# A change to a kernel

A Trainium2 kernel in Tile for eight cores. Each change is traced through the code before it is run; then its result is given, and at the end why.

## The inputs

From the reference program:

~~~python
kernel_name = 'mk_decoder_preln_d1_seqx_r4_aaf2dd'
~~~

The reference program's inputs, by name, type and shape, before any split over the cores:

~~~text
x: bfloat16 [4, 512, 512]
ctx_2048: bfloat16 [4, 512, 512]
L0_attn_W_qkv: bfloat16 [512, 1536]
L0_attn_W_out: bfloat16 [512, 512]
L0_attn_b_out: bfloat16 [512]
L0_xattn_Wq: bfloat16 [512, 512]
L0_xattn_Wk: bfloat16 [512, 512]
L0_xattn_Wv: bfloat16 [512, 512]
L0_ffn_router_weight: bfloat16 [512, 64]
L0_ffn_gate_proj: bfloat16 [64, 512, 192]
L0_ffn_up_proj: bfloat16 [64, 512, 192]
L0_ffn_down_proj: bfloat16 [64, 192, 512]
~~~

## The kernel

This version passes the check below.

~~~python
import numpy as np
import ml_dtypes
import concourse.bass as bass
import concourse.tile as tile
from concourse import mybir
from concourse.libnrt import PhysicalAddress, logical_to_physical_core_id
from concourse.kernels.custom_comms.operand import get_peer_info
F32 = mybir.dt.float32
F16 = mybir.dt.float16
BF = mybir.dt.bfloat16
I32 = mybir.dt.int32
ALU = mybir.AluOpType
AF = mybir.ActivationFunctionType
AX = mybir.AxisListType
ALLC = ("core_a", "core_b", "hbm")
NEG = -60000.0
def input_shard_spec():
    return {
        "x": (("core_a", "core_b"), None, None),
        "ctx_2048": (("core_a", "core_b"), "hbm", None),
        "L0_ffn_gate_proj": (ALLC, None, None),
        "L0_ffn_up_proj": (ALLC, None, None),
        "L0_ffn_down_proj": (ALLC, None, None),
    }
def _consts():
    p = np.arange(128)
    inv = 1.0 / 10000.0 ** (np.arange(0, 32, 2, dtype=np.float64) / 32)
    ang = np.repeat(np.arange(512)[None, :] * inv[:, None], 2, axis=0)
    cos = np.tile(np.cos(ang), (4, 1))
    sin = np.tile(np.sin(ang), (4, 1))
    own = p[:, None] >= p[None, :]
    prev = p[None, :] >= p[:, None]
    full = np.where(np.concatenate([prev, own], 1), 0.0, NEG)
    first = np.where(np.concatenate([np.zeros_like(prev), own], 1), 0.0, NEG)
    half = np.zeros((2, 128, 1024), np.float16)
    for h in range(2):
        pos = np.concatenate([np.arange(128, 256), np.arange(h * 256, h * 256 + 256)])
        half[h, :, 0:384] = cos[:, pos]
        half[h, :, 384:768] = sin[:, pos]
        half[h, :, 768:1024] = full if h else first
    rot = np.zeros((128, 128))
    ev = np.arange(0, 128, 2)
    rot[ev + 1, ev] = -1.0
    rot[ev, ev + 1] = 1.0
    strict = (p[:, None] < p[None, :]) * 1.0
    iota = np.tile(np.arange(16.0)[None], (128, 1))
    c16 = np.concatenate([np.eye(128), rot, full, strict, np.ones((128, 128)), iota, iota * 16], 1).astype(np.float16)
    rep = np.stack([(p[None, :] // 16 == k) & (p[None, :] % 16 == np.arange(32)[:, None] % 16) for k in range(8)], 1)
    par = np.stack([((p // 16) % 2 == k) * 1.0 for k in range(2)], 1)
    tokv = (np.arange(16)[None, :] * 128 + p[:, None]) + 1.0
    dummy = 2049.0 + np.arange(2)[None, :] * 128 + p[:, None]
    diag = (p[:, None] // 16 == np.arange(2)[None, :]) * 1.0
    c32 = np.concatenate([par, tokv, dummy, diag], 1).astype(np.float32)
    return half, c16, c32, rep.reshape(32, 1024).astype(np.float16), np.eye(128).astype(ml_dtypes.bfloat16)
def kernel(tc: tile.TileContext, ins: dict, outs: list) -> None:
    nc = tc.nc
    groups = [list(range(8))]
    half_np, c16_np, c32_np, rep_np, ib_np = _consts()
    half_d = nc.inline_tensor(half_np, name="k_half")
    c16_d = nc.inline_tensor(c16_np, name="k_c16")
    c32_d = nc.inline_tensor(c32_np, name="k_c32")
    rep_d = nc.inline_tensor(rep_np, name="k_rep")
    ib_d = nc.inline_tensor(ib_np, name="k_ib")
    XA = nc.dram_tensor("xa_all", [2048, 512], F16)
    PCs = [nc.dram_tensor("pc_part%d" % i, [2304, 512], BF) for i in range(2)]
    x_d, ctx_d = ins["x"], ins["ctx_2048"]
    pid = nc.sync.partition_id()
    half = nc.sync.snap(pid % 2)
    with (
        tc.sbuf_pool(name="const", bufs=1) as C,
        tc.sbuf_pool(name="work", bufs=2) as W,
        tc.sbuf_pool(name="exps", bufs=6) as X,
        tc.psum_pool(name="psc", bufs=2) as PS,
        tc.psum_pool(name="pmm", bufs=2) as PM,
        tc.psum_pool(name="pav", bufs=1) as PA,
    ):
        nc.scalar.preload_act_table_set("natural_log_exp_and_others")
        xs = C.tile([128, 3, 512], BF, name="xs")
        nc.sync.dma_start(out=xs[:, 1:3, :], in_=x_d[0, bass.ds(half * 256, 256), :].rearrange("(t p) d -> p t d", p=128))
        nc.sync.dma_start(out=xs[:, 0, :], in_=x_d[0, 128:256, :])
        c16 = C.tile([128, c16_np.shape[1]], F16, name="c16")
        nc.scalar.dma_start(out=c16[:], in_=c16_d[:, :])
        wqkv = C.tile([128, 4, 1536], BF, name="slot_wqkv")
        wq_src = ins["L0_attn_W_qkv"][:, :].rearrange("(k p) f -> p k f", p=128)
        hc_t = C.tile([128, 1024], F16, name="hc_t")
        raw = C.tile([128, 4, 4, 512], BF, name="slot_raw")
        ctx = raw[:, 3, 0:2, :]
        wraw = {"Wk": raw[:, 0], "Wv": raw[:, 1], "Wq": raw[:, 2]}
        def load_qkv(i):
            nc.sync.dma_start(out=wqkv[:, :, i * 384:(i + 1) * 384], in_=wq_src[:, :, i * 384:(i + 1) * 384])
        ib = C.tile([128, 128], BF, name="ib")
        nc.gpsimd.dma_start(out=ib[:], in_=ib_d[:, :])
        load_qkv(0)
        nc.sync.dma_start(out=hc_t[:], in_=half_d[bass.ds(half, 1), :, :].rearrange("o p f -> (o p) f"))
        load_qkv(1)
        nc.sync.dma_start(out=ctx, in_=ctx_d[0, :, :].rearrange("(t p) d -> p t d", p=128))
        load_qkv(2)
        load_qkv(3)
        for nm in ("Wk", "Wv", "Wq"):
            nc.sync.dma_start(out=wraw[nm], in_=ins["L0_xattn_" + nm][:, :].rearrange("(t p) d -> p t d", p=128))
        bout = C.tile([128, 512], BF, name="bout")
        nc.gpsimd.dma_start(out=bout[:], in_=ins["L0_attn_b_out"][:].partition_broadcast(128))
        c32 = C.tile([128, c32_np.shape[1]], F32, name="c32")
        nc.gpsimd.dma_start(out=c32[:], in_=c32_d[:, :])
        rept = C.tile([32, 1024], F16, name="rept")
        nc.gpsimd.dma_start(out=rept[:], in_=rep_d[:, :])
        wout = C.tile([128, 4, 512], BF, name="wout")
        nc.sync.dma_start(out=wout[:], in_=ins["L0_attn_W_out"][:, :].rearrange("(t p) d -> p t d", p=128))
        wr = C.tile([128, 4, 64], BF, name="wr")
        nc.sync.dma_start(out=wr[:], in_=ins["L0_ffn_router_weight"][:, :].rearrange("(t p) d -> p t d", p=128))
        wg = C.tile([128, 8, 4, 192], BF, name="wg")
        for e in range(8):
            nc.sync.dma_start(out=wg[:, e], in_=ins["L0_ffn_gate_proj"][e].rearrange("(p k) i -> p k i", k=4))
        zt = C.tile([128, 512], BF, name="zt")
        nc.gpsimd.memset(zt[:], 0.0)
        nc.gpsimd.tensor_tensor(zt[:, 0:8], zt[:, 0:8], zt[:, 8:16], ALU.add)
        for P in PCs:
            nc.sync.dma_start(out=P[:, :].rearrange("(a p) d -> p a d", p=128), in_=zt[:].unsqueeze(1).to_broadcast([128, 18, 512]))
        idf = c16[:, 0:128]
        rotm = c16[:, 128:256]
        mask1 = c16[:, 256:512]
        strict = c16[:, 512:640]
        ones = c16[:, 640:768]
        iota = c16[:, 768:784]
        iota16 = c16[:, 784:800]
        parm = c32[:, 0:2]
        tokv = c32[:, 2:18]
        dummy = c32[:, 18:20]
        diag = c32[:, 20:22]
        epst = C.tile([128, 2], F32, name="epst")
        nc.vector.memset(epst[:, 0:1], 1e-5)
        nc.vector.memset(epst[:, 1:2], 1e-6)
        eps5 = epst[:, 0:1]
        eps6 = epst[:, 1:2]
        cosT = hc_t[:, 0:384]
        sinT = hc_t[:, 384:768]
        mask0 = hc_t[:, 768:1024]
        def rsqrt(dst, src, scale, eps):
            nc.scalar.activation(dst, src, AF.Ln, bias=eps, scale=scale)
            nc.scalar.activation(dst, dst, AF.Exp, scale=-0.5)
        def layernorm(dst, src):
            st = W.tile([128, 6], F32, name="ln_st")
            mv = W.tile([128, 2], F32, name="ln_mv")
            rs = W.tile([128, 1], F32, name="ln_rs")
            nc.vector.bn_stats(st[:], src)
            nc.vector.bn_aggr(mv[:], st[:])
            rsqrt(rs[:], mv[:, 1:2], 1.0, eps5)
            nc.vector.tensor_scalar(dst, src, mv[:, 0:1], rs[:], ALU.subtract, ALU.mult)
        xnT = C.tile([128, 4, 384], F16, name="xnT")
        for t in (1, 2, 0):
            xn = W.tile([128, 512], F16, name="xn")
            layernorm(xn[:], xs[:, t, :])
            pt = PM.tile([128, 4, 128], F16, name="mm")
            for k in range(4):
                nc.tensor.transpose(pt[:, k, :], xn[:, k * 128:(k + 1) * 128], idf)
            nc.vector.tensor_copy(xnT[:, :, t * 128:(t + 1) * 128], pt[:])
        xres = C.tile([128, 2, 512], F32, name="xres")
        for t in range(2):
            nc.gpsimd.tensor_tensor(xres[:, t, :], xs[:, 1 + t, :], bout[:], ALU.add)
        wv3 = wqkv[:].rearrange("p k (f c) -> p k f c", c=3)
        qkv_t = C.tile([128, 4144], F16, name="slot_qkv")
        qT = qkv_t[:, 0:1024].rearrange("p (h n) -> p h n", h=4)
        kT = qkv_t[:, 1024:2560].rearrange("p (h n) -> p h n", h=4)
        def qk_units(hcs, wide):
            for hc in hcs:
                for c, n0, dst in ((0, 128, qT), (1, 0, kT)):
                    n = 384 - n0
                    if wide:
                        both = PS.tile([128, 2, 512], F32, name="sc")
                        pq, pr = both[:, 0, 0:n], both[:, 1, 0:n]
                    else:
                        pq = PM.tile([128, n], F32, name="mm")[:]
                    for k in range(4):
                        nc.tensor.matmul(pq, lhsT=wv3[:, k, hc * 128:(hc + 1) * 128, c], rhs=xnT[:, k, n0:384], start=(k == 0), stop=(k == 3))
                    qs = W.tile([128, n], F16, name="rp_s%d" % c)
                    nc.scalar.copy(qs[:], pq)
                    if not wide:
                        pr = PA.tile([128, n], F32, name=("avs", "av")[c])[:]
                    nc.tensor.matmul(pr, lhsT=rotm, rhs=qs[:], start=True, stop=True)
                    t1 = W.tile([128, n], F16, name="rp_1%d" % c)
                    t2 = W.tile([128, n], F16, name="rp_2%d" % c)
                    nc.gpsimd.tensor_tensor(t1[:], qs[:], cosT[:, n0:384], ALU.mult)
                    nc.vector.tensor_tensor(t2[:], pr, sinT[:, n0:384], ALU.mult)
                    (nc.gpsimd if wide else nc.vector).tensor_tensor(dst[:, hc, :], t1[:], t2[:], ALU.add)
                    yield
        def v_units():
            for t in range(3):
                pv = PM.tile([128, 512], F32, name="mm")
                for k in range(4):
                    nc.tensor.matmul(pv[:], lhsT=xnT[:, k, t * 128:(t + 1) * 128], rhs=wv3[:, k, :, 2], start=(k == 0), stop=(k == 3))
                nc.scalar.copy(vS[:, t, :, 0:32], pv[:].rearrange("p (h d) -> p h d", d=32))
                yield
        vS = qkv_t[:, 2560:4144].rearrange("p (t h d) -> p t h d", t=3, d=33)
        nc.gpsimd.memset(vS[:, :, :, 32:33], 1.0)
        def load_wu():
            wu = C.tile([128, 8, 4, 192], BF, name="slot_wqkv")
            for e in range(8):
                nc.sync.dma_start(out=wu[:, e], in_=ins["L0_ffn_up_proj"][e].rearrange("(p k) i -> p k i", k=4))
            return wu
        def join_w(wu):
            wct = C.tile([128, 4144], BF, name="slot_qkv")
            wc = wct[:, 0:4096].rearrange("p (e k m) -> p e k m", e=8, k=4)
            nc.gpsimd.tensor_copy(wc[:, :, :, 0:64], wg[:, :, :, 128:192])
            nc.gpsimd.tensor_copy(wc[:, :, :, 64:128], wu[:, :, :, 128:192])
            return wc
        wT = C.tile([128, 4, 4, 512], BF, name="slot_wT")
        def transposed(src, idx):
            dst = wT[:, idx]
            for i2 in range(2):
                pt = PS.tile([128, 2, 4, 128], BF, name="sc")
                for ii in range(2):
                    for o in range(4):
                        i = i2 * 2 + ii
                        nc.tensor.transpose(pt[:, ii, o, :], src[:, o, i * 128:(i + 1) * 128], ib[:])
                (nc.scalar.copy if i2 else nc.vector.tensor_copy)(dst[:, i2 * 2:i2 * 2 + 2, :], pt[:].rearrange("p a o f -> p a (o f)"))
                yield
        os_ = [C.tile([128, 512], F16, name="sa_o%d" % b) for b in range(2)]
        def self_attention(qb):
            mask = mask1 if qb else mask0
            o = os_[qb]
            scale = 1.0 / np.sqrt(32.0)
            for hp in range(2):
                av = PA.tile([128, 8, 33], F32, name="avs")
                for g in range(4):
                    sc = PM.tile([128, 2, 256], F32, name="mm")
                    ms = W.tile([128, 2, 256], F32, name="sa_ms")
                    nm = W.tile([128, 2], F32, name="sa_nm")
                    pe = W.tile([128, 2, 256], F16, name="sa_p")
                    for hi in range(2):
                        hc = hp * 2 + hi
                        nc.tensor.matmul(sc[:, hi, :], lhsT=qT[32 * g:32 * g + 32, hc, qb * 128:qb * 128 + 128], rhs=kT[32 * g:32 * g + 32, hc, qb * 128:qb * 128 + 256], start=True, stop=True)
                    for hi in range(2):
                        nc.vector.tensor_tensor_reduce(out=ms[:, hi, :], in0=sc[:, hi, :], in1=mask, scale=-scale, scalar=3.0e38, op0=ALU.add, op1=ALU.min, accum_out=nm[:, hi:hi + 1])
                        nc.scalar.activation(pe[:, hi, :], ms[:, hi, :], AF.Exp, bias=nm[:, hi:hi + 1], scale=-1.0)
                    yield
                    pt = PA.tile([128, 4, 128], F16, name="av")
                    for j in range(4):
                        nc.tensor.transpose(pt[:, j, :], pe[:, j // 2, (j % 2) * 128:(j % 2) * 128 + 128], idf)
                    pT = W.tile([128, 4, 128], F16, name="sa_pT")
                    (nc.scalar.copy if qb and g % 2 else nc.vector.tensor_copy)(pT[:], pt[:])
                    for hi in range(2):
                        hh = hi * 4 + g
                        for b in range(2):
                            nc.tensor.matmul(av[:, hh, :], lhsT=pT[:, hi * 2 + b, :], rhs=vS[:, qb + b, hp * 8 + hh, :], start=(b == 0), stop=(b == 1))
                    yield
                rc = W.tile([128, 8, 1], F32, name="sa_rc")
                nc.vector.reciprocal(rc[:], av[:, :, 32:33])
                nc.vector.tensor_tensor(o[:, hp * 256:hp * 256 + 256].rearrange("p (h d) -> p h d", d=32), av[:, :, 0:32], rc[:].to_broadcast([128, 8, 32]), ALU.mult)
        def out_proj(qb, PP, tg):
            o = os_[qb]
            x1 = xres[:, qb, :]
            oT = W.tile([128, 4, 128], F16, name="sa_oT")
            for hp in range(2):
                pt = PP.tile([128, 2, 128], F16, name=tg)
                for k in range(2):
                    nc.tensor.transpose(pt[:, k, :], o[:, hp * 256 + k * 128:hp * 256 + (k + 1) * 128], idf)
                nc.vector.tensor_copy(oT[:, 2 * hp:2 * hp + 2, :], pt[:])
            pp = PP.tile([128, 512], F32, name=tg)
            for k in range(4):
                nc.tensor.matmul(pp[:], lhsT=oT[:, k, :], rhs=wout[:, k, :], start=(k == 0), stop=(k == 3))
            nc.vector.tensor_tensor(x1, pp[:], xres[:, qb, :], ALU.add)
            yield
        GUARD = {mybir.EngineType.SP, mybir.EngineType.PE, mybir.EngineType.Activation, mybir.EngineType.DVE}
        safe_q = [C.tile([128, 32], F16, name="safe_q%d" % b) for b in range(2)]
        n_safe = [None, None]
        def bounded(dst, ss, rs):
            t = W.tile([128, 32], F32, name="bd")
            nc.gpsimd.tensor_tensor(t[:], rs, rs, ALU.mult)
            nc.gpsimd.tensor_tensor(t[:], t[:], ss, ALU.mult)
            nc.gpsimd.tensor_scalar(dst[:], t[:], 17.0, None, ALU.is_le)
        def xq(qb, x1, qx, PP, tg):
            xn = W.tile([128, 512], F16, name="xn")
            layernorm(xn[:], x1)
            pt = PP.tile([128, 4, 128], F16, name=tg)
            for k in range(4):
                nc.tensor.transpose(pt[:, k, :], xn[:, k * 128:(k + 1) * 128], idf)
            xT = W.tile([128, 4, 128], F16, name="x2T")
            nc.vector.tensor_copy(xT[:], pt[:])
            yield
            nh = 1 if qb else 2
            w = 512 // nh
            pqs = [PP.tile([128, w], F32, name=tg) for i in range(nh)]
            for i in range(nh):
                for k in range(4):
                    nc.tensor.matmul(pqs[i][:], lhsT=xT[:, k, :], rhs=wqT[:, k, i * w:i * w + w], start=(k == 0), stop=(k == 3))
            yield
            sq = W.tile([128, nh, w], F32, name="sq")
            ss = W.tile([128, nh, w // 16], F32, name="xq_ss")
            rs = W.tile([128, nh, w // 16], F32, name="xq_rs")
            qh = W.tile([128, nh, w], F16, name="xq_h")
            for i in range(nh):
                pq3 = pqs[i][:].rearrange("p (h d) -> p h d", d=16)
                nc.scalar.activation(sq[:, i], pqs[i][:], AF.Square)
                nc.vector.tensor_reduce(ss[:, i], sq[:, i].rearrange("p (h d) -> p h d", d=16), axis=AX.X, op=ALU.add)
                rsqrt(rs[:, i], ss[:, i], 1.0 / 16, eps6)
                nc.vector.tensor_tensor(qh[:, i].rearrange("p (h d) -> p h d", d=16), pq3, rs[:, i].unsqueeze(2).to_broadcast([128, w // 16, 16]), ALU.mult)
                nk = 4 // nh
                ptt = PP.tile([128, nk, 128], F16, name=tg)
                pt = ptt[:]
                for k in range(nk):
                    nc.tensor.transpose(pt[:, k, :], qh[:, i, k * 128:(k + 1) * 128], idf)
                f0 = i * nk
                nc.vector.tensor_scalar(qx[:, f0:f0 + nk, 0, :], pt, parm[:, 0:1], None, ALU.mult)
                nc.scalar.mul(qx[:, f0:f0 + nk, 1, :], pt, parm[:, 1:2])
            bounded(safe_q[qb], ss[:].rearrange("p i h -> p (i h)"), rs[:].rearrange("p i h -> p (i h)"))
            yield
        KV = C.tile([128, 2, 2176], F16, name="KV")
        kx = [KV[:, i, 0:1024].rearrange("p (f c) -> p f c", f=4) for i in range(2)]
        vx = [KV[:, i, 1024:2112].rearrange("p (c h d) -> p c h d", c=2, d=17) for i in range(2)]
        nc.gpsimd.memset(vx[0][:, :, :, 16:17], 1.0)
        def link(arm, src, dst):
            base = arm.logical - arm.logical % 8
            return get_peer_info(*[PhysicalAddress.from_phys(logical_to_physical_core_id(base + i, arm.node_id_4), node_id=arm.node_id_4) for i in (src, dst)])
        ctxT = wT[:, 0]
        wkvT = [wT[:, 1], wT[:, 2]]
        wqT = wT[:, 3]
        def ctx_units():
            pt = PS.tile([128, 4, 2, 128], BF, name="sc")
            for i in range(4):
                for o in range(2):
                    nc.tensor.transpose(pt[:, i, o, :], ctx[:, o, i * 128:(i + 1) * 128], ib[:])
            nc.vector.tensor_copy(ctxT[:, :, 0:256], pt[:].rearrange("p i o f -> p i (o f)"))
            yield
            yield from transposed(wraw["Wk"], 1)
            yield from transposed(wraw["Wv"], 2)
            yield from transposed(wraw["Wq"], 3)
            for t in range(2):
                yield from ctx_tile(t)
            for arm in tc.SwitchCoreId([mybir.EngineType.Pool]):
                rank = arm.logical % 8
                to = link(arm, rank, rank ^ 1)
                assert bin(to.peer_dma_mask).count("1") == 16
                cc.remote_dma(KV[:, 1], KV[:, 0], remote_sem=s_kv, pid=to.peer_pid, routing_id=to.peer_routing_id, dma_engine_mask=to.peer_dma_mask)
            cc.wait_inc(s_kv, 16, acquire=[KV[:, 1]])
            yield
        def ctx_tile(t):
            kh = W.tile([128, 512], F16, name="kh")
            pk = PS.tile([128, 2, 512], F32, name="sc")
            for r in range(2):
                for k in range(4):
                    nc.tensor.matmul(pk[:, r], lhsT=ctxT[:, k, t * 128:(t + 1) * 128], rhs=wkvT[r][:, k, :], start=(k == 0), stop=(k == 3))
            pkv = pk[:].rearrange("p r (h d c) -> p (r h) d c", d=16, c=2)
            sqt = W.tile([128, 512], F32, name="sq")
            sq = sqt[:].rearrange("p (h d) -> p h d", d=16)
            nc.scalar.activation(sq, pkv[:, :, :, 0], AF.Square)
            ss = W.tile([128, 32], F32, name="kx_ss")
            nc.vector.tensor_reduce(ss[:], sq, axis=AX.X, op=ALU.add)
            rs = W.tile([128, 32], F32, name="kx_rs")
            rsqrt(rs[:], ss[:], 1.0 / 16, eps6)
            nc.vector.tensor_tensor(kh[:].rearrange("p (h d) -> p h d", d=16), pkv[:, :, :, 0], rs[:].unsqueeze(2).to_broadcast([128, 32, 16]), ALU.mult)
            bounded(KV[:, 0, 2112 + t * 32:2144 + t * 32], ss[:], rs[:])
            nc.scalar.copy(vx[0][:, t, :, 0:16], pkv[:, :, :, 1])
            yield
            pt = PS.tile([128, 4, 128], F16, name="sc")
            for k in range(4):
                nc.tensor.transpose(pt[:, k, :], kh[:, k * 128:(k + 1) * 128], idf)
            nc.vector.tensor_copy(kx[0][:, :, t * 128:(t + 1) * 128], pt[:])
            yield
        VD = nc.dram_tensor("v_bounce", [32, 512, 16], F16)
        def exact(qx, x1, x2):
            for i in range(2):
                for c in range(2):
                    k0 = i * 256 + c * 128
                    nc.sync.dma_start(out=VD[:, k0:k0 + 128, :].rearrange("h p d -> p h d"), in_=vx[i][:, c, :, 0:16])
            for h in range(32):
                f, g, par = h // 8, h // 2 % 4, h % 2
                cols = slice(16 * h, 16 * h + 16)
                vb = C.tile([128, 512, 16], F16, name="slot_raw")
                nc.sync.dma_start(out=vb[:], in_=VD[h, :, :].partition_broadcast(128))
                sc = PM.tile([128, 2, 256], F32, name="mm")
                nc.tensor.matmul(sc[:], lhsT=qx[32 * g:32 * g + 32, f, par, :], rhs=KV[32 * g:32 * g + 32, :, f * 256:f * 256 + 256], start=True, stop=True)
                nm = W.tile([128, 2], F32, name="sa_nm")
                rc = W.tile([128, 8, 1], F32, name="xa_rc")
                nc.vector.tensor_reduce(nm[:, 0:1], sc[:], axis=AX.XY, op=ALU.max)
                nc.vector.tensor_scalar(nm[:, 0:1], nm[:, 0:1], -0.25, None, ALU.mult)
                pe = W.tile([128, 2, 256], F16, name="sa_p")
                nc.scalar.activation(pe[:], sc[:], AF.Exp, bias=nm[:, 0:1], scale=0.25, accum_out=rc[:, 0])
                nc.vector.tensor_tensor(vb[:], vb[:], pe[:].rearrange("p c n -> p (c n)").unsqueeze(2).to_broadcast([128, 512, 16]), ALU.mult)
                o = W.tile([128, 8, 16], F32, name="xa_t")
                nc.vector.tensor_reduce(o[:, 0, :], vb[:].rearrange("p n d -> p d n"), axis=AX.X, op=ALU.add)
                nc.vector.reciprocal(rc[:, 0], rc[:, 0])
                nc.vector.scalar_tensor_tensor(out=x2[:, cols], in0=o[:, 0, :], scalar=rc[:, 0], in1=x1[:, cols], op0=ALU.mult, op1=ALU.add)
        def xattention(qb, qx, x1, x2):
            def scores(f, gp):
                ex = []
                for cp in range(2):
                    sc = PS.tile([128, 2, 2, 256], F32, name="sc")
                    for gi in range(2):
                        g = gp * 2 + gi
                        for ci in range(2):
                            nc.tensor.matmul(sc[:, gi, ci, :], lhsT=kx[cp][32 * g:32 * g + 32, f, ci * 128:ci * 128 + 128], rhs=qx[32 * g:32 * g + 32, f, :, :], start=True, stop=True)
                    e = X.tile([128, 2, 2, 2, 128], F16, name="ex")
                    nc.scalar.activation(e[:].rearrange("p a b c q -> p (a b c q)"), sc[:].rearrange("p a b q -> p (a b q)"), AF.Exp, scale=0.25)
                    ex.append(e)
                return ex
            def count_safe():
                pn = PM.tile([1, 32], F32, name="mm")
                for i in range(5):
                    rhs = safe_q[qb][:] if i == 4 else KV[:, i // 2, 2112 + (i % 2) * 32:2144 + (i % 2) * 32]
                    nc.tensor.matmul(pn[:], lhsT=ones[:, 0:1], rhs=rhs, start=(i == 0), stop=(i == 4))
                ns = C.tile([1, 1], I32, name="n_safe%d" % qb)
                nf = C.tile([1, 1], F32, name="n_sum%d" % qb)
                nc.vector.tensor_reduce(nf[:], pn[:], axis=AX.X, op=ALU.add)
                nc.gpsimd.tensor_copy(ns[:], nf[:])
                n_safe[qb] = nc.values_load(ns[:], engines=GUARD, skip_runtime_bounds_check_because="only compared")
            units = [(f, gp) for f in range(4) for gp in range(2)]
            ex = scores(*units[0])
            av = None
            for i, (f, gp) in enumerate(units):
                nx = scores(*units[i + 1]) if i < 7 else None
                if i == 4:
                    count_safe()
                yield
                if gp == 0:
                    av = PA.tile([128, 8, 17], F32, name="av")
                for gi in range(2):
                    for par in range(2):
                        hh = (gp * 2 + gi) * 2 + par
                        for c in range(4):
                            nc.tensor.matmul(av[:, hh, :], lhsT=ex[c // 2][:, gi, c % 2, par, :], rhs=vx[c // 2][:, c % 2, f * 8 + hh, :], start=(c == 0), stop=(c == 3))
                ex = nx
                yield
                if gp == 1:
                    rc = W.tile([128, 8, 1], F32, name="xa_rc")
                    nc.vector.reciprocal(rc[:], av[:, :, 16:17])
                    t = W.tile([128, 8, 16], F32, name="xa_t")
                    nc.vector.tensor_tensor(t[:], av[:, :, 0:16], rc[:].to_broadcast([128, 8, 16]), ALU.mult)
                    nc.gpsimd.tensor_tensor(x2[:, f * 128:(f + 1) * 128], x1[:, f * 128:(f + 1) * 128], t[:].rearrange("p h d -> p (h d)"), ALU.add)
            with tc.If(n_safe[qb] != 128 * 160):
                exact(qx, x1, x2)
        def route(qb, xn3):
            pt = PM.tile([128, 4, 128], F16, name="mm")
            for k in range(4):
                nc.tensor.transpose(pt[:, k, :], xn3[:, k * 128:(k + 1) * 128], idf)
            xT = W.tile([128, 4, 128], F16, name="x2T")
            nc.vector.tensor_copy(xT[:], pt[:])
            pl = PM.tile([128, 64], F32, name="mm")
            for k in range(4):
                nc.tensor.matmul(pl[:], lhsT=xT[:, k, :], rhs=wr[:, k, :], start=(k == 0), stop=(k == 3))
            lg = W.tile([128, 64], F32, name="r_lg")
            nc.vector.tensor_copy(lg[:], pl[:])
            m8 = W.tile([128, 8], F32, name="r_m8")
            nc.vector.max(m8[:], lg[:])
            n0 = W.tile([128, 1], F32, name="r_n0")
            nc.vector.tensor_scalar(n0[:], m8[:, 0:1], -1.0, None, ALU.mult)
            e8 = W.tile([128, 8], F32, name="r_e8")
            s8 = W.tile([128, 1], F32, name="r_s8")
            nc.scalar.activation(e8[:], m8[:], AF.Exp, bias=n0[:], accum_out=s8[:])
            ea = W.tile([128, 64], F32, name="r_ea")
            nc.scalar.activation(ea[:], lg[:], AF.Exp, bias=n0[:])
            lr = W.tile([128, 64], F32, name="r_lr")
            nc.vector.match_replace(lr[:], m8[:], lg[:], -3.0e38)
            sel = W.tile([128, 64], F32, name="r_sel")
            nc.vector.tensor_tensor(sel[:], lr[:], lg[:], ALU.not_equal)
            rs = W.tile([128, 1], F32, name="r_rs")
            nc.vector.reciprocal(rs[:], s8[:])
            nc.vector.tensor_scalar(ea[:], ea[:], rs[:], 1e-30, ALU.mult, ALU.max)
            gt = C.tile([128, 64], F32, name="r_g%d" % qb)
            nc.vector.tensor_tensor(gt[:], ea[:], sel[:], ALU.mult)
            return gt
        GA = C.tile([128, 8, 2, 8], F32, name="GA")
        AA = C.tile([128, 8, 2, 512], BF, name="AA")
        AE = C.tile([128, 8, 2, 512], BF, name="AE")
        OB = C.tile([128, 8, 2, 512], BF, name="OB")
        XAv = XA[:, :].rearrange("(r b p) d -> r b p d", r=8, b=2)
        with tc.collective(replica_groups=groups, shared_outs=[KV[:], GA[:], AA[:], AE[:], OB[:], XA[:, :]], sems=19) as cc:
            s_x0, s_x1, s_g0, s_g1, s_kv = cc.sems[:5]
            x1s = [xres[:, b, :] for b in range(2)]
            x2s = []
            incs = [None, None]
            qxs = [C.tile([128, 4, 2, 128], F16, name="qx%d" % b) for b in range(2)]
            def xhead(qb):
                PP, tg = ((PS, "sc"), (PM, "mm"))[qb]
                yield from out_proj(qb, PP, tg)
                yield from xq(qb, x1s[qb], qxs[qb], PP, tg)
            def second():
                yield from self_attention(1)
                yield from xhead(1)
            def tail(qb):
                xn3 = C.tile([128, 512], F16, name="xn3_%d" % qb)
                layernorm(xn3[:], x2s[qb])
                ix = cc.remote_dma_broadcast_einops(XAv[:, qb], xn3[:], remote_sem=(s_x0, s_x1)[qb], repeat="R p f -> S R p f")
                yield
                gt = route(qb, xn3)
                ig = cc.remote_dma_broadcast_einops(GA[:, :, qb, :], gt[:].rearrange("p (s e) -> p s e", s=8), remote_sem=(s_g0, s_g1)[qb], rearrange="R p S e -> S p R e")
                incs[qb] = (ix, ig)
                yield
            def run(*streams):
                live = list(streams)
                while live:
                    for st, n in list(live):
                        for _ in range(n):
                            if next(st, StopIteration) is StopIteration:
                                live.remove((st, n))
                                break
            def lead():
                yield from qk_units((0, 1), False)
                yield from v_units()
                yield from self_attention(0)
            def side():
                yield from qk_units((2, 3), True)
                yield from ctx_units()
            run((lead(), 1), (side(), 1))
            wu = load_wu()
            sec = second()
            def part(it, n):
                for _ in range(n):
                    next(it)
                    yield
            run((xhead(0), 1))
            run((part(sec, 16), 1))
            x2s += [C.tile([128, 768], F32, name=("xs", "xnT")[b])[:, 0:512] for b in range(2)]
            run((xattention(0, qxs[0], x1s[0], x2s[0]), 1), (sec, 1))
            wc = join_w(wu)
            iox = C.tile([128, 2, 16, 16], F16, name="hc_t")
            for i in range(2):
                nc.gpsimd.tensor_scalar(iox[:, i], (iota16, iota)[i].unsqueeze(2).to_broadcast([128, 16, 16]), (0.0, -7.5)[i], None, ALU.add)
            less = C.tile([128, 128], F16, name="less")
            nc.gpsimd.memset(less[:], -7.5 / 128)
            run((xattention(1, qxs[1], x1s[1], x2s[1]), 2), (tail(0), 1))
            run((tail(1), 1))
            for qb in range(2):
                cc.wait_inc((s_g0, s_g1)[qb], incs[qb][1], acquire=[GA[:]])
                cc.wait_inc((s_x0, s_x1)[qb], incs[qb][0], acquire=[XA[:, :]])
            wd = C.tile([128, 8, 2, 512], BF, name="slot_wT")
            for e in range(8):
                nc.sync.dma_start(out=wd[:, e, 0], in_=ins["L0_ffn_down_proj"][e, 0:128, :])
                for o in (0, 64):
                    nc.sync.dma_start(out=wd[o:o + 64, e, 1], in_=ins["L0_ffn_down_proj"][e, 128:192, :])
            gav = GA[:].rearrange("p r b e -> p (r b) e")
            def by_slot(t):
                return t[:].rearrange("p e j -> p j e")
            sel = C.tile([128, 16, 8], F16, name="sel")
            nc.vector.tensor_scalar(sel[:], gav, 0.0, None, ALU.is_gt)
            wgt = C.tile([128, 8, 16], F16, name="wgt")
            nc.gpsimd.tensor_copy(by_slot(wgt), gav)
            tkv = C.tile([128, 8, 16], F16, name="tkv")
            nc.gpsimd.tensor_tensor(by_slot(tkv), sel[:], tokv.unsqueeze(2).to_broadcast([128, 16, 8]), ALU.mult)
            pp = PM.tile([128, 16, 8], F32, name="mm")
            nc.tensor.matmul(pp[:].rearrange("p j e -> p (j e)"), lhsT=ones, rhs=less[:], start=True, stop=False)
            nc.tensor.matmul(pp[:], lhsT=strict, rhs=sel[:], start=False, stop=False)
            for j in range(15):
                n = 15 - j
                nc.tensor.matmul(pp[:, j + 1:16, :], lhsT=ones, rhs=sel[:, j:j + 1, :].to_broadcast([128, n, 8]), start=False, stop=(j == 14))
            big = 1.5 * 2.0 ** 27
            hif = C.tile([128, 8, 16], F16, name="hif")
            nc.vector.tensor_scalar(by_slot(hif), pp[:], big, -big, ALU.add, ALU.add)
            lof = C.tile([128, 8, 16], F16, name="lof")
            nc.vector.tensor_tensor(by_slot(lof), pp[:], by_slot(hif), ALU.subtract)
            oh = C.tile([128, 4, 2048], F16, name="slot_raw")
            gidx = C.tile([128, 8, 2], I32, name="gidx")
            sidx = C.tile([128, 8, 2], I32, name="sidx")
            slots = C.tile([128, 8, 2, 2], F32, name="slots")
            def build(e0, n):
                flat = oh[:, :, 256 * e0:256 * (e0 + n)]
                shape = [128, n, 16, 16]
                ohl, ohh, rt, rw = [flat[:, i].rearrange("p (e l j) -> p e l j", l=16, j=16) for i in range(4)]
                def bc(t):
                    return t[:, e0:e0 + n, :].unsqueeze(2).to_broadcast(shape)
                def io(i):
                    return iox[:, i].unsqueeze(1).to_broadcast(shape)
                nc.vector.tensor_tensor(ohh, bc(hif), io(0), ALU.is_equal)
                nc.vector.tensor_tensor(rt, ohh, bc(tkv), ALU.mult)
                nc.vector.tensor_tensor(ohl, bc(lof), io(1), ALU.is_equal)
                nc.vector.tensor_tensor(rw, ohh, bc(wgt), ALU.mult)
                by_j = flat.rearrange("p t (m j) -> p j t m", j=16)
                rows = 16 * n
                pt16 = (PA if e0 >= 2 else PM).tile([rows, 2, n, 16], F32, name="avs" if e0 >= 2 else "mm")
                for j in range(16):
                    nc.tensor.matmul(pt16[:], lhsT=by_j[:, j, 0], rhs=by_j[:, j, 2:4], start=(j == 0), stop=(j == 15))
                t16 = W.tile([rows, 2, n, 16], F16, name="t16_%d" % n)
                for t in range(2):
                    nc.vector.tensor_tensor(t16[:, t], pt16[:, t], diag[0:rows, 0:n].unsqueeze(2).to_broadcast([rows, n, 16]), ALU.mult)
                pw = (PA if e0 >= 2 else PM).tile([128, 2, n, 2], F32, name="av" if e0 >= 2 else "mm")
                t16v = t16[:].rearrange("p t e (h a) -> p (t e h) a", a=8)
                for k in range(8):
                    nc.tensor.matmul(pw[:].rearrange("p t e h -> p (t e h)"), lhsT=rept[0:rows, k * 128:(k + 1) * 128], rhs=t16v[:, :, k], start=(k == 0), stop=(k == 7))
                sl = slots[:, e0:e0 + n]
                nc.vector.tensor_scalar(gidx[:, e0:e0 + n, :], pw[:, 0], -1.0, 0.0, ALU.add, ALU.max)
                nc.vector.tensor_copy(sl, pw[:].rearrange("p t e h -> p e t h"))
                dm = W.tile([128, n, 2], F32, name="dm_%d" % n)
                nc.vector.scalar_tensor_tensor(out=dm[:], in0=sl[:, :, 0, :], scalar=0.0, in1=dummy.unsqueeze(1).to_broadcast([128, n, 2]), op0=ALU.is_equal, op1=ALU.mult)
                nc.vector.scalar_tensor_tensor(out=sidx[:, e0:e0 + n, :], in0=sl[:, :, 0, :], scalar=-1.0, in1=dm[:], op0=ALU.add, op1=ALU.add)
            def gather(e):
                xe = X.tile([128, 2, 512], F16, name="ex") if e < 6 else C.tile([128, 2, 512], F16, name="qx%d" % (e - 6))
                for h in range(2):
                    nc.gpsimd.indirect_dma_start(out=xe[:, h, :], out_offset=None, in_=XA[:, :], in_offset=bass.IndirectOffsetOnAxis(ap=gidx[:, e, h:h + 1], axis=0))
                return xe
            def front(e, xe):
                pt = PM.tile([128, 4, 2, 128], F16, name="mm")
                for h in range(2):
                    xv = xe[:, h, :].rearrange("p (d k) -> p k d", k=4)
                    for k in range(4):
                        nc.tensor.transpose(pt[:, k, h, :], xv[:, k, :], idf)
                xeT = W.tile([128, 4, 256], F16, name="sa_ms")
                (nc.scalar.copy if e in (1, 2, 3) else nc.vector.tensor_copy)(xeT[:], pt[:].rearrange("p k h s -> p k (h s)"))
                gu = PS.tile([128, 4, 256], F32, name="sc")
                others = []
                for i in range(3):
                    for k in range(4):
                        lhsT = (wg[:, e, k, 0:128], wc[:, e, k, :], wu[:, e, k, 0:128])[i]
                        mm = nc.tensor.matmul(gu[:, (0, 3, 2)[i], :], lhsT=lhsT, rhs=xeT[:, k, :], start=(k == 0), stop=(k == 3))
                        if i:
                            others.append(mm)
                return gu, others
            def mid(gu_others):
                gu, others = gu_others
                sg = W.tile([128, 2, 256], F32, name="sq")
                hT = W.tile([128, 2, 256], BF, name="sa_p")
                gate = nc.scalar.activation(sg[:, 0, :], gu[:, 0, :], AF.Silu)
                for mm in others:
                    tc.declare_no_dep(gate.ins, mm.ins, reason="the gate has a PSUM bank of its own")
                nc.scalar.activation(sg[64:128, 1, :], gu[0:64, 3, :], AF.Silu)
                nc.vector.tensor_tensor(hT[:, 0, :], sg[:, 0, :], gu[:, 2, :], ALU.mult)
                for h in range(2):
                    hs = slice(h * 128, h * 128 + 128)
                    nc.vector.tensor_tensor(hT[64 * h:64 * h + 64, 1, hs], sg[64:128, 1, hs], gu[64:128, 3, hs], ALU.mult)
                return hT
            def back(e, hT):
                pys, yts = [], []
                for h in range(2):
                    py = PA.tile([128, 512], F32, name=("avs", "av")[h])
                    nc.tensor.matmul(py[:], lhsT=hT[:, 0, h * 128:(h + 1) * 128], rhs=wd[:, e, 0, :], start=True, stop=False)
                    pys.append(py)
                for h in range(2):
                    o = slice(64 * h, 64 * h + 64)
                    nc.tensor.matmul(pys[h][:], lhsT=hT[o, 1, h * 128:(h + 1) * 128], rhs=wd[o, e, 1, :], start=False, stop=True)
                for h in range(2):
                    yt = W.tile([128, 512], BF, name=("sa_pT", "sa_oT")[h])
                    if h == 0 or e < 2:
                        nc.scalar.mul(yt[:], pys[h][:], slots[:, e, 1, h:h + 1])
                    else:
                        nc.vector.tensor_scalar(yt[:], pys[h][:], slots[:, e, 1, h:h + 1], None, ALU.mult)
                    yts.append(yt)
                return yts
            early = [1, 0, 1, 0, 1, 0, 1, 0]
            def owned(i):
                return PCs[i][0:2048, :].rearrange("(s b p) d -> b s p d", s=8, b=2)
            def scatter(e, yts):
                cur = []
                for h in range(2):
                    i = nc.gpsimd.indirect_dma_start(out=PCs[early[e]][:, :], out_offset=bass.IndirectOffsetOnAxis(ap=sidx[:, e, h:h + 1], axis=0), in_=yts[h][:], in_offset=None, compute_op=ALU.add)
                    if cur:
                        tc.declare_no_dep(i.ins, cur[0].ins, reason="slots of one expert are distinct tokens")
                    cur.append(i)
            xes = {}
            def fetch(*es):
                for e in es:
                    xes[e] = gather(e)
            with tc.manual_schedule(engines={mybir.EngineType.Pool}):
                build(0, 1)
                fetch(0)
                build(1, 1)
                fetch(1)
                build(2, 2)
                fetch(2, 3)
                build(4, 2)
                fetch(4, 5)
                gus, hTs = {}, {}
                gus[0] = front(0, xes.pop(0))
                build(6, 2)
                fetch(6, 7)
                gus[1] = front(1, xes.pop(1))
                hTs[0] = mid(gus.pop(0))
                for e in range(8):
                    if e + 2 < 7:
                        gus[e + 2] = front(e + 2, xes.pop(e + 2))
                    if e + 1 < 7:
                        hTs[e + 1] = mid(gus.pop(e + 1))
                    scatter(e, back(e, hTs.pop(e)))
                    if e == 6:
                        hTs[7] = mid(front(7, xes.pop(7)))
            pieces = [(b, c, c + 256) for b in range(2) for c in (0, 256)]
            def send(i, q):
                b, c0, c1 = pieces[q]
                return cc.remote_dma_broadcast_einops((AA, AE)[i][:, :, b, c0:c1], owned(i)[b][:, :, c0:c1], remote_sem=cc.sems[5 + 4 * i + q], local_sem=cc.sems[17], rearrange="R S p d -> S p R d")
            pid_o = nc.partition_id([mybir.EngineType.SP, mybir.EngineType.Activation])
            sent = {}
            for i, q in [(1, 0), (1, 1), (1, 2), (1, 3), (0, 0), (0, 1), (0, 2)]:
                sent[i, q] = send(i, q)
                if (i, q) == (1, 1):
                    b, c0, c1 = pieces[1]
                    cc.wait_inc(cc.sems[10], sent[1, 1], acquire=[AE[:, :, b, c0:c1]], block_collective=True)
            outv = outs[0][:, :, :].rearrange("n s d -> (n s) d").rearrange("(r b p) d -> b p r d", r=8, b=2)
            def combine(i, q):
                T = (AA, AE)[i]
                b, c0, c1 = pieces[q]
                if (i, q) != (1, 1):
                    cc.wait_inc(cc.sems[5 + 4 * i + q], sent[i, q], acquire=[T[:, :, b, c0:c1]])
                x2 = x2s[b][:, c0:c1]
                pft = PM.tile([128, 512], F32, name="mm")
                pf = pft[:, 0:256]
                for r in range(6):
                    nc.tensor.matmul(pf, lhsT=ib[:], rhs=T[:, r, b, c0:c1], start=(r == 0), stop=(r == 5))
                part_v = W.tile([128, 512], F32, name="sq")[:, 0:256]
                nc.vector.tensor_tensor(part_v, T[:, 6, b, c0:c1], T[:, 7, b, c0:c1], ALU.add)
                nc.vector.tensor_tensor(part_v, part_v, x2, ALU.add)
                nc.vector.tensor_tensor(x2 if i else OB[:, 0, b, c0:c1], pf, part_v, ALU.add)
            def forward(qs, total_sent):
                for arm in tc.SwitchCoreId([mybir.EngineType.Pool]):
                    rank = arm.logical % 8
                    to = link(arm, rank or 1, 0)
                    total = sum(bin(link(arm, r, 0).peer_dma_mask).count("1") for r in range(1, 8))
                    for i in qs:
                        b, c0, c1 = pieces[i]
                        s_o = cc.sems[13 + i]
                        if rank:
                            cc.remote_dma(OB[:, rank, b, c0:c1], OB[:, 0, b, c0:c1], remote_sem=s_o, pid=to.peer_pid, routing_id=to.peer_routing_id, dma_engine_mask=to.peer_dma_mask, local_sem=cc.sems[18])
                        else:
                            cc.wait_inc(s_o, total, acquire=[OB[:, 1:8, b, c0:c1]])
                    if rank and total_sent:
                        cc.wait_inc(cc.sems[18], total_sent * bin(to.peer_dma_mask).count("1"), acquire_for_writing=[OB[:, 0]], block_collective=True)
            with tc.manual_schedule(engines={mybir.EngineType.DVE}):
                for q in range(4):
                    combine(1, q)
                combine(0, 0)
            forward((0,), 0)
            sent[0, 3] = send(0, 3)
            with tc.manual_schedule(engines={mybir.EngineType.DVE}):
                for q in range(1, 4):
                    combine(0, q)
            forward((1, 2, 3), 4)
            cc.wait_inc(cc.sems[17], 8 * nc.gpsimd.remote_dma_broadcast_local_sem_inc, acquire_for_writing=[PCs[0][:, :], PCs[1][:, :]], block_collective=True)
            with tc.If(pid_o == 0):
                for b in range(2):
                    nc.scalar.dma_start(out=outv[b][:, 0:1, :], in_=OB[:, 0:1, b, :])
                for b, c0, c1 in pieces:
                    nc.sync.dma_start(out=outv[b][:, 1:8, c0:c1], in_=OB[:, 1:8, b, c0:c1])
~~~

## The check

Each version is built for the chip and then run in the instruction-level simulator with its race detector on. The run must end, and the outputs must be finite and agree with the reference within bounds. A version can fail by a data race, a semaphore race, a deadlock, NaN or inf, wrong values, a read of memory that it has not written, or a refusal by the build. The simulator fills memory that was never written with NaN and refuses most reads of bytes that still belong to an earlier tile. Tile gives a tile its slot at its first write; tiles of one tag take their slots in the order in which the code first writes them, while other ready work may be reordered; a deadlock over slots is found when the kernel is built. The race detector takes semaphore waits and drains, with what follows from them, as order. Queue order serves between TensorE's matmuls and transposes, except in the row-tile case below; on another engine it does not order a compute instruction's write after an earlier compute instruction's read, whatever the distance. It also counts as data races, when nothing orders them, two engines on one PSUM bank and 32-partition quadrant, reads included; two matmuls from different row tiles of one tiling mode into one bank and quadrant; and two Pool instructions in which different Q7 cores both read or both write the same 16 partitions, the cores being counted from each operand's start partition. A wait on an engine's compute instruction covers its earlier compute instructions. Most reads of SBUF or PSUM bytes last written under another tensor's name are refused, padding included.

## Change 1, to the kernel above

~~~diff
--- before.py
+++ after.py
@@ -610,8 +610,9 @@
                 gate = nc.scalar.activation(sg[:, 0, :], gu[:, 0, :], AF.Silu)
                 for mm in others:
                     tc.declare_no_dep(gate.ins, mm.ins, reason="the gate has a PSUM bank of its own")
-                nc.scalar.activation(sg[64:128, 1, :], gu[0:64, 3, :], AF.Silu)
-                nc.vector.tensor_tensor(hT[:, 0, :], sg[:, 0, :], gu[:, 2, :], ALU.mult)
+                joint = nc.scalar.activation(sg[64:128, 1, :], gu[0:64, 3, :], AF.Silu)
+                first = nc.vector.tensor_tensor(hT[:, 0, :], sg[:, 0, :], gu[:, 2, :], ALU.mult)
+                tc.declare_no_dep(first.ins, joint.ins, reason="the first 128 hidden columns read another part of the tile")
                 for h in range(2):
                     hs = slice(h * 128, h * 128 + 128)
                     nc.vector.tensor_tensor(hT[64 * h:64 * h + 64, 1, hs], sg[64:128, 1, hs], gu[64:128, 3, hs], ALU.mult)
~~~

### Trace

1. The diff, hunk by hunk (one hunk, in `mid`).
 - `joint = nc.scalar.activation(sg[64:128, 1, :], gu[0:64, 3, :], AF.Silu)`: the same instruction, now named. It reads PSUM tile `gu` (tag "sc", pool PS) and writes `sg` (tag "sq").
 - `first = nc.vector.tensor_tensor(hT[:, 0, :], sg[:, 0, :], gu[:, 2, :], ALU.mult)`: the same instruction, now named.
 - `tc.declare_no_dep(first.ins, joint.ins, ...)`: new. It drops the edge between the two. No shape, slot, tag or semaphore index changes.

2. The two names. Both are bound in `mid` before use, and `.ins` is used the same way on `gate` and `mm`. The argument order is later instruction first, as in `tc.declare_no_dep(i.ins, cur[0].ins, ...)`. No operand changed, so legality and space stand. Closed.

3. PSUM layout of `gu = PS.tile([128, 4, 256], F32, name="sc")`. One index is 256 * 4 = 1024 bytes, and the tile is 4096 bytes, which is two 2 KiB banks. Indices 0 and 1 lie in the first bank, and indices 2 and 3 in the second. The matmuls write `gu[:, (0, 3, 2)[i], :]`: i = 0 goes to the first bank, i = 1 and i = 2 to the second. `gate` reads index 0, alone in the first bank, so its own reason holds.

4. Do `joint` and `first` touch different bytes? In SBUF, `joint` writes `sg[64:128, 1, :]` and `first` reads `sg[:, 0, :]`, which are disjoint. In PSUM, `joint` reads index 3, partitions 0 to 63, bytes 1024 to 2047 of the second bank. `first` reads index 2, partitions 0 to 127, bytes 0 to 1023 of that same bank. The bytes are disjoint, so the stated reason is true of bytes and values.

5. Is disjointness enough in PSUM? The Trainium skill's PSUM page says that ScalarE and VectorE accesses to one bank and 32-partition quadrant at the same time collide, reads against reads included, even at disjoint columns. `joint` touches quadrants 0 and 1 of the second bank, and `first` touches quadrants 0 to 3. The pair therefore needs an order, and the only direct edge for it was the same-bank dependency of two engines in one tensor. That is the edge the new line drops.

6. Does another edge order them? Taking e = 0:
 - `first` needs `gate` (it reads `sg[:, 0, :]`) and the i = 2 matmuls. Its ScalarE wait is for `gate` only.
 - `gate` is written ahead of `joint` and, with its matmul edges dropped, is ready after the i = 0 group. `joint` needs the i = 1 group, and the i = 2 group too by the same-bank rule. So `gate` precedes `joint` on ScalarE. A wait on `gate` covers earlier ScalarE instructions, and `joint` is a later one.
 - `joint` waits for TensorE and for its `sg` slot. It waits for nothing that `first` produces.
 After the last i = 2 matmul both are ready: `joint` on ScalarE and `first` on VectorE, on one bank, with no wait between them.

7. Could the later products supply the order? `nc.vector.tensor_tensor(hT[64 * h:64 * h + 64, 1, hs], sg[64:128, 1, hs], gu[64:128, 3, hs], ALU.mult)` reads `joint`'s output and waits for it. It is written after `first`, so it orders itself after `joint` and leaves `first` unordered.

8. Middle and last trips. `mid` runs for e = 0 to 7. `gus[e + 2] = front(...)` gives each expert its own tile from the two slots of "sc", and each allocation has the same bank split. At e = 3 and at `hTs[7] = mid(front(7, xes.pop(7)))` the same pair recurs. `tc.manual_schedule` names only Pool, so it fixes no order across ScalarE and VectorE. An unrelated VectorE wait might order one trip by chance; no printed line does so for all eight.

9. Slot reuse of `gu`, `sg` and `hT`: releases depend on all accessors, and both instructions still count as accessors of their tiles. The next front's matmuls therefore still wait for both. No deadlock follows, since only an edge was removed. Values would stay right if the reads did not collide.

10. Weighing. The one fault is the second bank of `gu`, read by ScalarE (`joint`) and VectorE (`first`) in quadrants 0 and 1 with no wait between them. The check counts two engines on one bank and quadrant as a data race, reads included. It is met at the first expert's `mid`, before any output is compared. The forecast is a data race reported as a PSUM bank conflict.

Verdict before the run: it fails with a data race (chance of passing: 4 in 100).

### Result

The version failed with a data race.

~~~text
concourse.bass_interp.WorkerRaceCondition: Worker process crashed during simulation: 1 (exit code 1), 2 (exit code 1), 3 (exit code 1), 4 (exit code 1), 5 (exit code 1), 6 (exit code 1), 7 (exit code 1), 8 (exit code 1)
Worker 1 raised bass_rust.PsumBankConflict: PSUM bank conflict (core 0): Activation READ(sc_3376) and the earlier DVE READ(sc_3376) both use PSUM bank 3, partitions 0-31, and nothing orders them: the earlier instruction is DVE instruction #234 and engine Activation is only synchronized with DVE instructions through #225. Two engines may not access one 2048-byte PSUM bank within the same 32-partition quadrant at the same time, reads included and whether or not their bytes overlap (here partitions 0-127 on DVE and 0-63 on Activation): the bank is one single-ported RAM per partition and the hardw [cut]
Prior Instruction I-3469 : DVE TensorTensor wait:S[Activation_88]>=185 out=[dt.bfloat16@sa_p_3466_set:[[512, 128], [1, 256]]] in=[dt.float32@sq_3465_set:[[512, 128], [1, 256]], dt.float32@sc_3376_set+512:[[1024, 128], [1, 256]]] op=AluOpType.mult  layer=timed_kernel
Current Instruction I-3468 : ACT Activation out=[dt.float32@sq_3465_set+33024:[[512, 64], [1, 256]]] in=[dt.float32@sc_3376_set+768:[[1024, 64], [1, 256]], 0, 1, 0] func=ActivationFunctionType.Silu  update:S[Activation_88]++1 layer=timed_kernel
Prior Instruction Traceback:
File "kernel.py", line 665, in kernel
hTs[0] = mid(gus.pop(0))
File "kernel.py", line 614, in mid
first = nc.vector.tensor_tensor(hT[:, 0, :], sg[:, 0, :], gu[:, 2, :], ALU.mult)
Current
~~~

## Trying a fix

Steps 5 and 6 found this. I-3469 (DVE #234, `sc_3376_set+512`) is `first`; I-3468 (Activation, `+768`) is `joint`. Both offsets lie in the second bank of `gu`, bank 3. Activation is synchronized with DVE only through #225. Writing `first` ahead of `joint` orders them without making `first` wait.

~~~diff
--- before.py
+++ after.py
@@ -611,7 +611,6 @@
                 for mm in others:
                     tc.declare_no_dep(gate.ins, mm.ins, reason="the gate has a PSUM bank of its own")
-                joint = nc.scalar.activation(sg[64:128, 1, :], gu[0:64, 3, :], AF.Silu)
-                first = nc.vector.tensor_tensor(hT[:, 0, :], sg[:, 0, :], gu[:, 2, :], ALU.mult)
-                tc.declare_no_dep(first.ins, joint.ins, reason="the first 128 hidden columns read another part of the tile")
+                nc.vector.tensor_tensor(hT[:, 0, :], sg[:, 0, :], gu[:, 2, :], ALU.mult)
+                nc.scalar.activation(sg[64:128, 1, :], gu[0:64, 3, :], AF.Silu)
                 for h in range(2):
                     hs = slice(h * 128, h * 128 + 128)
~~~

The first product no longer depends on the joint activation. With the dropped edge back, the same-bank rule makes the activation wait for the product, and the later products wait for the activation. All bytes and values stay. Tags `sq` and `sa_p` keep their first-write order, so no slot cycle appears. The remaining risk is changed scheduling that uncovers a conflict elsewhere, which seems small. Chance of passing: 93 in 100.

The patched version passed the check.

The run confirms that the order `first`, then the joint activation, clears the conflict in the check; the patched version was not run on a chip. The patch cures the fault: the activation now waits for the first product, so the two reads of the second bank are ordered, and the first product still does not wait for that activation. It gives up their overlap, since the activation and the later products wait for the first product. Deleting the `declare_no_dep` line alone would restore an order too, but undo the change.

## Why change 1 failed

The rule is one engine at a time per PSUM bank and 32-partition quadrant, reads included. It stands in the message and on the PSUM page of the Trainium skill. In the passing kernel the automatic same-bank edge made the first product wait for the joint activation. That page measured ScalarE and VectorE reads colliding with wrong data and an error, so a chip run that overlaps them is harmed (not run).

The trace in hindsight. Steps 5 and 6 decided it and hold. Step 5 set disjoint bytes aside and applied the bank and quadrant rule; step 6 showed that the wait on `gate` cannot cover the later activation. The traceback at `hTs[0] = mid(gus.pop(0))` confirms the first trip. The doubt in step 8, whether an unrelated wait might order a trip by chance, is settled for e = 0 alone: the failing version stopped there, and the patched version orders the pair in every trip. The passing run showed no second fault.

To carry over. When a declared non-dependency leaves accesses of two engines to one PSUM tile unordered, reads or writes, compare the 2 KiB banks and 32-partition quadrants of the two operands, since disjoint bytes in one bank and quadrant still conflict.
